# A change to a kernel

A Trainium2 kernel in raw Bass for eight cores. Each change is traced through the code before it is run; then its result is given, and at the end why.

## The inputs

The reference program's inputs, by name, type and shape, before any split over the cores:

~~~text
L0_attn_u: float32 [2, 1024, 128]
L0_attn_in_proj_w: float32 [776, 128]
L0_attn_conv1d_w: float32 [512, 1, 7]
L0_attn_conv1d_b: float32 [512]
L0_attn_dt_bias: float32 [4]
L0_attn_A_log: float32 [4]
L0_attn_D_w: float32 [4, 256]
L0_attn_D_b: float32 [4]
L0_attn_rms_w: float32 [256]
L0_attn_outproj_w: float32 [128, 256]
L0_ffn_ln1_w: float32 [4, 128]
L0_ffn_ln2_w: float32 [4, 128]
L0_ffn_wq: float32 [4, 128, 1024]
L0_ffn_wk: float32 [4, 128, 256]
L0_ffn_wv: float32 [4, 128, 256]
L0_ffn_wo: float32 [4, 1024, 128]
L0_ffn_wr: float32 [4, 128, 8]
L0_ffn_wg: float32 [4, 8, 128, 256]
L0_ffn_wu: float32 [4, 8, 128, 256]
L0_ffn_wd: float32 [4, 8, 256, 128]
~~~

## The kernel

This version passes the check below. Parts that the changes do not touch are left out, as marked.

~~~python
from contextlib import ExitStack
import numpy as np
import concourse.bass as bass
from concourse import mybir
F32 = mybir.dt.float32
F32R = mybir.dt.float32r
BF16 = mybir.dt.bfloat16
U32 = mybir.dt.uint32
ALU = mybir.AluOpType
ACT = mybir.ActivationFunctionType
AX = mybir.AxisListType
CORES = 8
P = 128
BATCH, SEQ, DM = 2, 1024, 128
SHARE = CORES // BATCH
OWN = SEQ // SHARE
OT = OWN // P
NT = SEQ // P
CW = 512
NCH = SEQ // CW
CT = CW // P
SH, SP, SN = 4, 64, 64
DI = SH * SP
TAPS = 7
PAD = TAPS // 2
CONV_ORDER = [0, 3, 1, 2]
CONV_PE = [3, 2]
RMS_EPS = 1e-5
NCHUNK = NT
NV = 2 * NCHUNK
LAYERS, NH, NKV, HD, FF, NE = 4, 16, 4, 64, 256, 8
LAST = LAYERS - 1
REP = NH // NKV
QW = REP * HD
WQKV = QW + P
WLAY = 2 + NE + NKV * HD
THETA, EPS = 10000.0, 1e-5
CLIP = 100.0
ROT = HD // 2
R_PROB, R_STAGE = 4, 3
LAG_RECIP, LAG_T, LAG_SPREAD, LAG_PV, LAG_O, LAG_DOWN = 1, 3, 3, 5, 6, 2
QUADS = [
    (0, 1), (0, 3), (0, 2), (0, 0), (1, 3), (1, 1), (1, 0), (1, 2), (2, 0), (2, 3), (2, 1), (2, 2), (3, 2), (3, 3),
    (3, 0), (3, 1), (0, 5), (0, 6), (0, 4), (0, 7), (1, 7), (1, 4), (1, 6), (1, 5), (2, 7), (2, 6), (2, 5), (2, 4),
    (3, 7), (3, 6), (3, 5), (3, 4),
]
QUADS_LAST = [(0, 0), (1, 0), (0, 1), (1, 1), (2, 0), (2, 1), (3, 1), (3, 0)]
FIRST_HALVES = 2
OWN_QUERIES = {3: (0, 1), 4: (0,), 5: (1,)}
QUERY_SLOTS = 3
BLOCKS = list(dict.fromkeys((g, qt // CT) for g, qt in QUADS))
QKV_GROUPS = [(l, g) for l in range(LAST) for g, _ in BLOCKS] + [(LAST, g) for g in range(NKV)]
START = 71
GAP_LAST, GAP_HALVES, GAP_MOE = 12, 13, 16
POSITIONS = {
    ("qk_split", 0): -65, ("qk_split", 1): -40, ("norm", 0, 0): -14, ("tr", 0, 0): -12,
    ("qk", 0, 0, 0): (-11, 2, 3, 4), ("qk", 0, 2, 0): (-9, 2, 3, 4),
    ("qk", 1, 0, 0): (-8, 2, 5, 6), ("qk", 0, 1, 0): (-6, 2, 3, 4), ("qk_split", 2): -5,
    ("qk", 1, 1, 0): (-4, 2, 4, 5), ("qk", 1, 2, 0): (-2, 2, 3, 4), ("v", 0): 0, ("qk_split", 3): 1,
    ("v", 1): 1, ("norm", 0, 1): 6, ("qk", 2, 0, 0): (6, 5, 8, 9), ("tr", 0, 1): 10,
    ("qk", 2, 1, 0): (15, 2, 8, 9), ("qk", 2, 2, 0): (17, 1, 7, 10), ("qk_split", 4): 22,
    ("wo", 0, 0): 23, ("qk", 3, 0, 0): (26, 4, 9, 10), ("qk", 3, 1, 0): (29, 2, 10, 11),
    ("qk", 3, 2, 0): (34, 2, 8, 9), ("qk_split", 5): 38, ("wo", 1, 0): 38,
    ("qk", 0, 0, 1): (41, 1, 8, 9), ("v", 2): 43, ("qk", 0, 1, 1): (46, 2, 8, 9),
    ("qk", 0, 2, 1): (48, 3, 11, 12), ("v", 3): 51, ("wo", 2, 0): 55, ("qk_split", 6): 57,
    ("qk", 1, 0, 1): (59, 3, 7, 8), ("qk", 1, 1, 1): (63, 2, 4, 5), ("qk", 1, 2, 1): (66, 2, 4, 5),
    ("qk", 2, 0, 1): (69, 3, 4, 6), ("wo", 3, 0): 71, ("norm", 1, 0): 74, ("qk_split", 7): 75,
    ("tr", 1, 0): 76, ("qk", 2, 1, 1): (78, 1, 4, 5), ("rt", 0): 81, ("qk", 2, 2, 1): (82, 1, 5, 6),
    ("wo", 0, 1): 86, ("qk", 3, 0, 1): (95, 1, 4, 5), ("qk", 3, 2, 1): (98, 1, 5, 6),
    ("qk", 3, 1, 1): (99, 1, 4, 5), ("wo", 1, 1): 103, ("gu_split", 0): 108, ("wo", 2, 1): 122,
    ("gu_split", 1): 123, ("wo", 3, 1): 135, ("norm", 1, 1): 136, ("tr", 1, 1): 139, ("rt", 1): 141,
}
POSITIONS_LAST = {
    ("qk_split", 0): -62, ("qk_split", 1): -60, ("norm", 0, 0): -25, ("tr", 0, 0): -22,
    ("qk", 1, 0, 0): (-21, 1, 5, 8), ("qk", 0, 0, 0): (-16, 3, 5, 7), ("selh", 0): -14,
    ("qk", 0, 4, 0): (-12, 2, 4, 5), ("v", 0): -11, ("v", 1): -10, ("selx", 0): -9, ("norm", 0, 1): -8,
    ("qk", 1, 4, 0): (-8, 2, 5, 7), ("tr", 0, 1): -6, ("selh", 1): -4, ("qk", 0, 5, 0): (-3, 2, 4, 5),
    ("v", 2): -2, ("qk", 0, 0, 1): (0, 2, 5, 6), ("qk_split", 2): 3, ("selx", 1): 3,
    ("qk", 1, 0, 1): (4, 1, 4, 7), ("qk", 1, 5, 0): (7, 1, 4, 6), ("qk_split", 3): 8, ("v", 3): 11,
    ("qk", 2, 0, 0): (19, 2, 5, 6), ("qk", 2, 3, 0): (21, 2, 5, 6), ("qk", 3, 0, 0): (23, 2, 3, 4),
    ("qk", 2, 0, 1): (26, 2, 4, 5), ("qk", 3, 3, 0): (28, 1, 3, 4), ("gu_split", 0): 30,
    ("qk", 3, 0, 1): (31, 2, 4, 5), ("wo", 1, 0): 34, ("wo", 0, 0): 36, ("gu_split", 1): 37, ("wo", 2, 0): 47,
    ("wo", 3, 0): 49, ("norm", 1, 0): 50, ("tr", 1, 0): 54, ("rt", 0): 58,
}
POSITIONS_FIRST = {
    ("qk_split", 0): -57, ("norm", 0, 0): -30, ("x1", 1): -26, ("tr", 0, 0): -20,
    ("qk", 0, 0, 0): (-13, 2, 5, 6), ("qk_split", 1): -13, ("qk", 0, 2, 0): (-10, 1, 2, 6),
    ("qk", 0, 1, 0): (-9, 3, 4, 5), ("v", 1): -8, ("qk", 1, 1, 0): (-1, 3, 5, 6), ("qk_split", 2): 0,
    ("qk", 1, 0, 0): (2, 1, 5, 6), ("v", 0): 3, ("qk", 1, 2, 0): (5, 2, 3, 6), ("x1", 0): 6,
    ("qk", 2, 0, 0): (7, 1, 7, 9), ("qk", 2, 1, 0): (15, 1, 7, 8), ("qk", 2, 2, 0): (18, 3, 6, 9),
    ("qk_split", 3): 19, ("qk_split", 4): 20,
}
def make_schedule():
    slots, lags, first = [], {}, []
    def put(main=None):
        slots.append({"main": main, "side": None, "norm": None, "qk_split": None, "gu_split": None})
    for _ in range(START):
        put()
    for l in range(LAYERS):
        if l == LAST:
            for _ in range(GAP_LAST):
                put()
        first.append(len(slots))
        for n, (g, qt) in enumerate(QUADS_LAST if l == LAST else QUADS):
            if l == LAST and n == FIRST_HALVES:
                for _ in range(GAP_HALVES):
                    put()
            nk = (qt + 1) * CT if l == LAST else qt + 1
            for p in range(REP // 2):
                for hh in range(2):
# ... lines 111 to 120 left out
    for _ in range(10):
        put()
    def stand(k, field, what):
        assert slots[k][field] is None, (k, field, slots[k][field], what)
        slots[k][field] = what
# ... lines 126 to 142 left out
SLOTS, LAGS = make_schedule()
NS = len(SLOTS)
def numbered(what):
    found = [(k, what(s)) for k, s in enumerate(SLOTS) if what(s) is not None]
    return {thing: n for n, (_, thing) in enumerate(found)}, [k for k, _ in found]
def of_kind(field, kind):
    return lambda s: s[field] if s[field] and s[field][0] == kind else None
UNIT, UNIT_SLOT = numbered(of_kind("main", "unit"))
GU, GU_SLOT = numbered(of_kind("main", "gu"))
SIDE, SIDE_SLOT = numbered(lambda s: s["side"])
ITEM, ITEM_SLOT = numbered(of_kind("side", "qk"))
WO, WO_SLOT = numbered(of_kind("side", "wo"))
ROUTER, ROUTER_SLOT = numbered(of_kind("side", "rt"))
VALUES, _ = numbered(of_kind("side", "v"))
NORM, NORM_SLOT = numbered(lambda s: s["norm"])
GU_SPLIT, GU_SPLIT_SLOT = numbered(lambda s: s["gu_split"])
QK_SPLIT, QK_SPLIT_SLOT = numbered(lambda s: s["qk_split"])
UNITS, GUS, ITEMS = list(UNIT), list(GU), list(ITEM)
CHUNKS = [(n, part) for n, u in enumerate(UNITS) for part in range(2 if u[6] > CT else 1)]
CHUNK = {c: n for n, c in enumerate(CHUNKS)}
def last_chunk(n):
    return CHUNK.get((n, 1), CHUNK[n, 0])
def place_scores():
    used, places = [-1] * 4, []
    for n, u in enumerate(UNITS):
        sets = [(b,) for b in range(4)] if u[6] <= CT else [(0, 1), (2, 3)]
        banks = min(sets, key=lambda bs: (max(used[b] for b in bs), bs))
        places.append((banks[0], max(used[b] for b in banks)))
        for b in banks:
            used[b] = n
    return places
SCORES = place_scores()
def first_unit(l):
    return sum(u[1] < l for u in UNITS)
def first_gu(l):
    return sum(m[1] < l for m in GUS)
def out_of(n):
    _, l, g, qt, *_ = UNITS[n]
    return WO["wo", l, g, qt // CT if l < LAST else 0]
def tail(events, at, lag):
    return events[at - lag] if 0 <= at - lag < NS else None
def main_at(k, kind):
    m = SLOTS[k]["main"] if 0 <= k < NS else None
    return m if m and m[0] == kind else None
def side_at(k):
    return SLOTS[k]["side"] if 0 <= k < NS else None
def norm_at(k):
    return SLOTS[k]["norm"] if 0 <= k < NS else None
def items_at(k, stage):
    return [ev for ev in ITEMS if ITEM_SLOT[ITEM[ev]] + LAGS[ev][stage] == k]
def tiles_of(l, w, c):
    return OT if l == LAST and w == 1 else CT
def expert_width(l):
    return OWN if l == LAST else CW
def own_cols(what):
    halves = OWN_QUERIES[what]
    return slice(halves[0] * P, (halves[-1] + 1) * P)
def item_width(what):
    return 2 * P * len(OWN_QUERIES[what]) if what in OWN_QUERIES else CW
def query_slot(l, g, c):
    return g % 2 if l == LAST else (l * len(BLOCKS) + BLOCKS.index((g, c))) % QUERY_SLOTS
def qkv_of(ev):
    _, l, g, _, c = ev
    return l * len(BLOCKS) + (g if l == LAST else BLOCKS.index((g, c)))
def block_of(n):
    _, l, g, qt, *_ = UNITS[n]
    return ((l, g) if l == LAST else (l, BLOCKS.index((g, qt // CT)))), query_slot(l, g, qt // CT)
def scores_before(ev):
    _, l, g, what, c = ev
    if what == 0:
        done = [n for n, u in enumerate(UNITS) if u[1] < l and u[2] == g]
    else:
        block = (l, g) if l == LAST else (l, BLOCKS.index((g, c)))
        done = [n for n in range(len(UNITS)) if block_of(n)[0] < block and block_of(n)[1] == query_slot(l, g, c)]
    return done[-1] + 1 if done else 0
def build(nc, u_tok, u_feat, w_in, conv_w, w_scan_out, rope, rope_own, mask_own, select_own, w_attn, w_o, w_layer,
          w_gate_up, w_down, out):
    with ExitStack() as ctx:
        def sb(name, shape, dt=F32):
            return ctx.enter_context(nc.sbuf_tensor(name, shape, dt))
        def sem(name):
            return ctx.enter_context(nc.semaphore(name))
# ... lines 225 to 232 left out
        sin_t = sb("sin_t", [P, SEQ])
        cos_own = sb("cos_own", [P, OWN])
        sin_own = sb("sin_own", [P, OWN])
        own_T = sb("own_T", [P, OWN])
        select = sb("select", [P, CT, P])
        mask_b = sb("mask_b", [P, CW], BF16)
# ... lines 239 to 242 left out
        wo = sb("wo", [P, 2, 2, DM])
# ... lines 244 to 246 left out
        qs = sb("qs", [P, QUERY_SLOTS, REP, CW], F32R)
# ... lines 248 to 263 left out
        R_ROW = 32
# ... lines 265 to 276 left out
        ARENA = 23040
        arena = sb("arena", [P, ARENA])
        at = [0]
# ... lines 280 to 296 left out
        o_t = cut(2, 2, CW)
# ... lines 298 to 300 left out
        SCAN_END = at[0]
# ... lines 302 to 306 left out
        SEQP = SEQ + 2 * PAD
# ... lines 308 to 357 left out
        ps_s = ctx.enter_context(nc.psum_tensor("ps_s", [P, 2, 2 * CW], F32))
        ps_t = ctx.enter_context(nc.psum_tensor("ps_t", [P, 2, CW], F32))
        ps_o = ctx.enter_context(nc.psum_tensor("ps_o", [P, 2, CW], F32))
        def bank(i):
            if i < 4:
                return ps_s[:, i // 2, (i % 2) * CW:(i % 2 + 1) * CW]
            return (ps_t if i < 6 else ps_o)[:, i % 2, :]
        side_bank = bank(7)
        def head_rows(j):
            return ps_o[:, 0, j % 2 * 2 * P:(j % 2 + 1) * 2 * P].rearrange("p (a n) -> p a n", a=2)
        ps_scores = ps_s[:, :, :].rearrange("p a b -> p (a b)")
        def scores_of(n, lo, hi):
            return ps_scores[:, SCORES[n][0] * CW + lo:SCORES[n][0] * CW + hi]
# ... lines 371 to 432 left out
        s_side = sem("s_side")
# ... lines 434 to 474 left out
        block = ctx.enter_context(nc.Block())
        def scan_unit(v):
            c, d = v // 2, v % 2
            return c, d, c if d == 0 else NT - 1 - c
        def c_cols(t, d):
            return c_pad[:, d, t * P + 2 * d:t * P + 2 * d + P]
        def tiles_done(p):
            return slice(CT - 1 - p, CT + 1 + p, 2 * p + 1)
        conv_dve = [(0, 0, CW), (0, CW, CW), (1, 0, CW), (1, CW, CW), (2, 0, CW), (2, 3 * OWN, OWN)]
        conv_pe = [(3, 0, CW), (3, CW, CW), (2, CW, OWN)]
        unt_banks, so_banks = (3, 0, 1, 0), (2, 3, 2, 3)
        def heads(v):
            return v.rearrange("p (h e) -> p h e", h=SH)
        def item_of(buffer, ev):
            _, _, _, what, _ = ev
            place = buffer[:, ITEM[ev] % 2, 0:item_width(what)]
            return place.rearrange("p (a n) -> p a n", a=2) if what in OWN_QUERIES else place
        def item_table(ev, own, full):
            _, _, _, what, c = ev
            if what in OWN_QUERIES:
                return own[:, own_cols(what)].unsqueeze(1).to_broadcast([P, 2, item_width(what) // 2])
            return full[:, c * CW:(c + 1) * CW]
        def times_cosine(engine, ev):
            return engine.tensor_tensor(item_of(ra, ev), item_of(q_sb, ev), item_table(ev, cos_own, cos_t), ALU.mult)
        def times_sine(engine, ev):
            return engine.tensor_tensor(item_of(rb, ev), item_of(rb, ev), item_table(ev, sin_own, sin_t), ALU.mult)
        def high_parts(ev):
            _, l, g, what, c = ev
            b = query_slot(l, g, c)
            if what == 0:
                return [(k_hi[:, g, c * CW:(c + 1) * CW], lambda v: v)]
            top, bottom = slice(0, HD), slice(HD, P)
            if what not in OWN_QUERIES:
                return [(qs[rows, b, 2 * (what - 1) + h, :], lambda v, rows=rows: v[rows])
                        for h, rows in enumerate((top, bottom))]
            return [(qs[rows, b, 2 * pair + h, own_cols(what)], lambda v, rows=rows, pair=pair: v[rows, pair, :])
                    for h, rows in enumerate((top, bottom)) for pair in range(2)]
        def stream(l, w):
            return x_own if (l, w) == (LAST, 1) else x
        def clips_before(l, w, c):
            return NORM[l, w, c] - NCH
        N_RV = 13
        N_VAR = NT
        @block.sync
        def _(sp):
            sp.dma_start(wsm[:, 0:4 * P], w_in[:, 0:4 * P]).then_inc(s_in, 16)
# ... lines 521 to 530 left out
            sp.dma_start(sin_own[:, :], rope_own[1]).then_inc(s_own, 16)
            for n, part in enumerate(mask_parts):
                sp.dma_start(part, mask_own[:, n * OWN:(n + 1) * OWN]).then_inc(s_own, 16)
            def load_qkv(i):
                l, g = QKV_GROUPS[i]
                sp.dma_start(wqkv[:, i % 2, :], w_attn[l * NKV + g]).then_inc(s_wqkv[i % 2], 16)
            def load_wo(n):
                _, l, g, _ = list(WO)[n]
                sp.dma_start(wo[:, n % 2, :, :], w_o[l * NKV + g]).then_inc(s_wo[n % 2], 16)
            def load_layer(l):
                sp.dma_start(wlay[:, l % 2, :], w_layer[l]).then_inc(s_wl[l % 2], 16)
            def load_expert(j):
                sp.dma_start(w_stage[:, j % R_STAGE, :], w_gate_up[j // (NCH * NE) * NE + j % NE])\
                    .then_inc(s_we[j % R_STAGE], 16)
            def load_down(l):
                sp.dma_start(wd[:, :, :], w_down[l]).then_inc(s_wd, 16)
# ... lines 547 to 554 left out
            for k in range(NS):
                ev = side_at(k - 1)
                if ev and ev[0] == "qk":
                    i, w = ITEM[ev], item_width(ev[3])
                    sp.wait_ge(s_sf, SIDE[ev] + 1)
                    for n in range(P // ROT):
                        to, fr = slice(n * ROT, (n + 1) * ROT), slice((n ^ 1) * ROT, ((n ^ 1) + 1) * ROT)
# ... lines 562 to 567 left out
                if ev and ev[0] == "wo" and WO[ev] + 2 < len(WO):
                    sp.wait_ge(s_side, SIDE[ev] + 1)
                    load_wo(WO[ev] + 2)
                if ev and ev[0] == "rt" and ev[2] == NCH - 1 and ev[1] + 2 < LAYERS:
                    sp.wait_ge(s_side, SIDE[ev] + 1)
                    load_layer(ev[1] + 2)
                j = SLOTS[k]["gu_split"]
# ... lines 575 to 588 left out
            def fill(ap, value):
                steps[0] += 1
                pool.memset(ap, value).then_inc(s_cstep, 1)
            def keep(ap, pattern, base, ch, fill_value):
                pool.affine_select(out=ap, in_=ap, compare_op=ALU.is_ge, fill=fill_value, base=base,
                                   pattern=pattern, channel_multiplier=ch).then_inc(s_const, 1)
# ... lines 595 to 620 left out
            def root(n, tiles=slice(0, NT)):
                pool.wait_ge(s_var, n + 1)
                pool.tensor_tensor(rstd[:, tiles], var[:, tiles], neg_half[:, tiles], ALU.pow).then_inc(s_pow, 1)
# ... lines 624 to 654 left out
            def add_expert(m):
                _, l, c, e, _ = GUS[m]
                yi, dst, tiles = m // 2, stream(l, 1), slice(c * CT, c * CT + tiles_of(l, 1, c))
                pool.wait_ge(s_yw, yi + 1)
                if e:
                    pool.wait_ge(s_ya, yi)
                else:
                    pool.wait_ge(s_clip, clips_before(l, 1, c) + 1)
                pool.tensor_tensor(dst[:, tiles, :], dst[:, tiles, :], y_sb[:, yi % 2, 0:tiles_of(l, 1, c), :], ALU.add)\
                    .then_inc(s_ya, 1)
# ... lines 665 to 673 left out
        def _(act):
# ... lines 675 to 687 left out
            def silu(part):
# ... lines 689 to 700 left out
                else:
                    act.wait_ge(s_conv, conv_dve.index(part) + 1)
                    ins = act.activation(xbT[:, j, cols], xbT[:, j, cols], ACT.Silu)
                ins.then_inc(s_silu, 1)
# ... lines 705 to 730 left out
            def skip(t):
                for h in range(SH):
                    ins = act.activation(y[:, t, h * SP:(h + 1) * SP], xb[:, t, h * SP:(h + 1) * SP], ACT.Copy,
                                         scale=d_t[:, t, h:h + 1])
                ins.then_inc(s_yi, 1)
            def tile_squares(p):
                act.wait_ge(s_yr, NT + 2 * p + 2)
                for t in range(NT)[tiles_done(p)]:
                    ins = act.activation(squares[:, t, :], y[:, t, :], ACT.Square, accum_out=ssq[:, t:t + 1])
                ins.then_inc(s_ssq, 1)
# ... lines 741 to 763 left out
            def side_out(ev):
                kind, i = ev[0], SIDE[ev]
                if kind in ("tr", "selh", "x1", "selx", "v", "qk"):
                    act.wait_ge(s_side, i + 1)
                if kind == "tr":
                    _, l, w, c = ev
# ... lines 770 to 787 left out
                if kind == "v":
                    act.activation(v_all[:, 2 * ev[2]:2 * ev[2] + 2, :],
                                   side_bank.rearrange("p (t n) -> p t n", t=2), ACT.Copy).then_inc(s_sf, 1)
                if kind == "qk":
                    n = ITEM[ev]
                    if n >= 2:
                        act.wait_ge(s_rs, n - 1)
                    w = item_width(ev[3])
                    act.activation(q_sb[:, n % 2, 0:w], side_bank[:, 0:w], ACT.Copy).then_inc(s_sf, 1)
            def high(ev):
                act.wait_ge(s_rs, ITEM[ev] + 1)
                if scores_before(ev):
                    act.wait_ge(s_s, scores_before(ev))
                for out_piece, piece in high_parts(ev):
                    ins = act.activation(out_piece, piece(item_of(ra, ev)), ACT.Copy)
                ins.then_inc(s_hi, 1)
            def transposed_out(n):
                quad, p, hh, nk = n // 4 % 2, UNITS[n][4], UNITS[n][5], UNITS[n][6]
                for part in range(2 if nk > CT else 1):
                    ch = CHUNK[n, part]
                    k0, k1 = part * CT, min(nk, part * CT + CT)
                    act.wait_ge(s_t, ch + 1)
                    if n // 4 >= 2:
                        act.wait_ge(s_pv, n // 4 - 1)
                    act.activation(prob_t[:, quad, p, hh, k0:k1, :],
                                   ps_t[:, ch % 2, 0:(k1 - k0) * P].rearrange("p (k n) -> p k n", n=P),
                                   ACT.Copy).then_inc(s_ev, 1)
            def spread_out(j):
                act.wait_ge(s_rt, j + 1)
                if j >= 2:
                    act.wait_ge(s_oe, j - 1)
                act.activation(r_out[:, j % 2, :, :], head_rows(j), ACT.Copy).then_inc(s_rw, 1)
# ... lines 820 to 833 left out
            def gate(m):
                _, l, c, e, fh = GUS[m]
                n = expert_width(l)
                act.wait_ge(s_gu, m + 1)
                if m >= 2:
                    act.wait_ge(s_a, m - 1)
                if m < first_gu(l) + 2:
                    act.wait_ge(s_t, last_chunk(first_unit(l + 1) - R_PROB) + 1)
                act.activation(sg[:, m % 2, 0:n], bank(m % 2 * 2)[:, 0:n], ACT.Silu).then_inc(s_sg, 1)
            def weigh_expert(m):
                _, l, c, e, _ = GUS[m]
                yi = m // 2
                act.wait_ge(s_dn, yi + 1)
                act.wait_ge(s_rv, (ROUTER["rt", l, c] + 1) * N_RV)
                if yi >= 2:
                    act.wait_ge(s_ya, yi - 1)
# ... lines 850 to 855 left out
            def router_exp(ev):
                _, l, c = ev
                tiles = slice(c * CT, c * CT + tiles_of(l, 1, c))
                act.wait_ge(s_rv, ROUTER[ev] * N_RV + 1)
                act.activation(pe_[:, tiles, :], pe_[:, tiles, :], ACT.Exp).then_inc(s_re, 1)
            def qk_high(i):
                act.wait_ge(s_wqkv[i % 2], 16 * (i // 2 + 1))
                done = [ev for ev in ITEMS if qkv_of(ev) == i - 2]
                if done:
                    act.wait_ge(s_side, SIDE[done[-1]] + 1)
                act.activation(wqk_hi[:, i % 2, 0:QW], wqkv[:, i % 2, 0:QW], ACT.Copy)
                act.activation(wqk_hi[:, i % 2, QW:], wqkv[:, i % 2, QW:], ACT.Copy, scale=HD ** -0.5).then_inc(s_qhi, 1)
            def expert_high(j):
                act.wait_ge(s_we[j % R_STAGE], 16 * (j // R_STAGE + 1))
                if j >= 2:
                    act.wait_ge(s_gu, 2 * (j - 1))
                act.activation(wg_hi[:, j % 2, :], w_stage[:, j % R_STAGE, :], ACT.Copy).then_inc(s_ghi, 1)
# ... lines 873 to 901 left out
        def _(dve):
            vs = [0]
            def step(ins):
                vs[0] += 1
                ins.then_inc(s_vs, 1)
                dve.wait_ge(s_vs, vs[0])
# ... lines 908 to 910 left out
            def convolve(*parts):
                for j, _, _ in parts:
                    dve.wait_ge(s_pje, CONV_ORDER.index(j) * NCH + NCH)
                for k in range(TAPS):
                    for j, col, n in parts:
# ... lines 916 to 968 left out
            def own_products(v):
                return bank(4 + v % 2).rearrange("p (a q e) -> p a q e", a=2, q=4)[:, :, 0:4:3, :]
            def by_pairs(ap):
                return ap.rearrange("p (a b e) -> p a b e", a=2, b=2)
# ... lines 973 to 998 left out
            def tile_variances(p):
                dve.wait_ge(s_ssq, p + 1)
                dve.tensor_scalar(var[:, tiles_done(p)], ssq[:, tiles_done(p)], 1.0 / DI, RMS_EPS, ALU.mult, ALU.add)\
                    .then_inc(s_var, 1)
            def gated(p):
                dve.wait_ge(s_pow, p + 1)
                dve.wait_ge(s_zs, NT // 2)
                for t in range(NT)[tiles_done(p)]:
                    ins = dve.scalar_tensor_tensor(out=y[:, t, :], in0=y[:, t, :], scalar=rstd[:, t:t + 1],
                                                   in1=gates[:, t, :], op0=ALU.mult, op1=ALU.mult)
                ins.then_inc(s_un, 1)
# ... lines 1010 to 1033 left out
            def moments(src, tiles):
                for t in range(NT)[tiles]:
                    step(dve.bn_stats(bn[:, t % 2, :], src[:, t, :]))
                    step(dve.bn_aggr(mean_var[:, t, :], bn[:, t % 2, :]))
                dve.tensor_scalar(var[:, tiles], mean_var[:, tiles, 1], EPS, None, ALU.add).then_inc(s_var, 1)
            def normalise(src, t):
                return dve.tensor_scalar(src[:, t, :], src[:, t, :], mean_var[:, t, 0:1], rstd[:, t:t + 1],
                                         ALU.subtract, ALU.mult)
# ... lines 1042 to 1056 left out
            def clip(src, tiles):
                clips[0] += 1
                dve.tensor_scalar(src[:, tiles, :], src[:, tiles, :], -CLIP, CLIP, ALU.max, ALU.min)\
                    .then_inc(s_clip, 1)
                dve.wait_ge(s_clip, clips[0])
            def norm_squares(l, w, c):
                src, n, q = stream(l, w), tiles_of(l, w, c), NORM[l, w, c]
                tiles = slice(c * CT, c * CT + n)
                if w:
                    dve.wait_ge(s_sf, SIDE["wo", l, NKV - 1, c] + 1)
                elif l:
                    dve.wait_ge(s_ya, GU["gu", l - 1, c, NE - 1, 1] // 2 + 1)
                if l or w:
                    clip(src, tiles)
                if q >= 1:
                    before = [i for ev, i in SIDE.items() if ev[0] in ("tr", "selh") and SIDE_SLOT[i] < NORM_SLOT[q]]
                    dve.wait_ge(s_side, before[-1] + 1)
                for t in range(n):
                    ins = dve.tensor_tensor_reduce(out=hn[:, t, :], in0=src[:, c * CT + t, :], in1=src[:, c * CT + t, :],
# ... lines 1076 to 1080 left out
            def norm_scale(l, w, c):
                src, n, q = stream(l, w), tiles_of(l, w, c), NORM[l, w, c]
                tiles = slice(c * CT, c * CT + n)
                dve.wait_ge(s_pow, N_VAR + q + 1)
                dve.tensor_tensor(hn[:, 0:n, :], src[:, tiles, :],
                                  rstd[:, tiles].unsqueeze(2).to_broadcast([P, n, DM]), ALU.mult).then_inc(s_hn, 1)
            def side_add(ev):
                _, l, g, c = ev
                dst, n = stream(l, 1), tiles_of(l, 1, c)
                dve.wait_ge(s_side, SIDE[ev] + 1)
                tiles = slice(c * CT, c * CT + n)
                dve.tensor_tensor(dst[:, tiles, :], side_bank[:, 0:n * P].rearrange("p (t d) -> p t d", t=n),
                                  dst[:, tiles, :], ALU.add).then_inc(s_sf, 1)
            def norm_low(ev):
                kind, i = ev[0], SIDE[ev]
                dve.wait_ge(s_sf, i + 1)
                if kind == "tr":
                    _, l, w, c = ev
                    cols = slice(c * CW, c * CW + tiles_of(l, w, c) * P)
                    dve.tensor_tensor(h_lo[:, cols], hT[:, cols], h_hi[:, cols].bitcast(F32), ALU.subtract)\
                        .then_inc(s_hl, 1)
                else:
                    cols = slice(ev[1] * P, (ev[1] + 1) * P)
                    dve.tensor_tensor(own_lo[:, cols], own_T[:, cols], own_hi[:, cols].bitcast(F32), ALU.subtract)\
                        .then_inc(s_ol, 1)
            def multiply(ev):
                i = ITEM[ev]
                dve.wait_ge(s_sf, SIDE[ev] + 1)
                if i >= 2:
                    dve.wait_ge(s_lo, i - 1)
                times_cosine(dve, ev).then_inc(s_rc, 1)
            def rotate(ev):
                i = ITEM[ev]
                dve.wait_ge(s_swap[i % 2], 64 * (i // 2 + 1))
                times_sine(dve, ev).then_inc(s_rp, 1)
                dve.wait_ge(s_rc, i + 1)
                dve.wait_ge(s_rp, i + 1)
                dve.tensor_tensor(item_of(ra, ev), item_of(ra, ev), item_of(rb, ev), ALU.add).then_inc(s_rs, 1)
            def low(ev):
                _, l, g, what, c = ev
                cols, b = slice(c * CW, (c + 1) * CW), query_slot(l, g, c)
                dve.wait_ge(s_hi, ITEM[ev] + 1)
                if what == 0:
                    ins = dve.tensor_tensor(k_lo[:, g, cols], item_of(ra, ev), k_hi[:, g, cols].bitcast(F32), ALU.subtract)
                else:
                    for p in range(2) if what in OWN_QUERIES else (what - 1,):
                        src = item_of(ra, ev)[:, p, :] if what in OWN_QUERIES else item_of(ra, ev)
                        dst = own_cols(what) if what in OWN_QUERIES else slice(0, CW)
                        for h in range(2):
                            own, other = slice(h * HD, (h + 1) * HD), slice((1 - h) * HD, (2 - h) * HD)
                            ins = dve.tensor_tensor(qs[other, b, 2 * p + h, dst], src[own],
                                                    qs[own, b, 2 * p + h, dst].bitcast(F32), ALU.subtract)
                ins.then_inc(s_lo, 1)
            def maximum(n):
                dve.wait_ge(s_s, n + 1)
                dve.tensor_reduce(negmax[:, n % R_ROW:n % R_ROW + 1], scores_of(n, 0, UNITS[n][6] * P), AX.X, ALU.max,
                                  negate=True).then_inc(s_m, 1)
            def row_recips(j):
                dve.wait_ge(s_e, 4 * j + 4)
                col = 4 * j % R_ROW
                if j >= 1:
                    dve.wait_ge(s_rt, j)
                dve.reciprocal(rrow[:, 0:4], rowsum[:, col:col + 4]).then_inc(s_r, 1)
                dve.wait_ge(s_r, j + 1)
                dve.tensor_copy(r_wide[:, :].rearrange("p (h d) -> p h d", d=HD),
                                rrow[:, 0:4].unsqueeze(2).to_broadcast([P, 4, HD])).then_inc(s_w, 1)
            def quad_out(n):
                j = n // 4
                ring, col = out_of(n) % 2, UNITS[n][3] % CT * P
                dve.wait_ge(s_rw, j + 1)
                dve.wait_ge(s_pv, j + 1)
                if out_of(n) >= 2:
                    dve.wait_ge(s_side, SIDE[list(WO)[out_of(n) - 2]] + 1)
                dve.tensor_tensor(o_t[:, ring, :, col:col + P],
                                  head_rows(j), r_out[:, j % 2, :, :], ALU.mult).then_inc(s_oe, 1)
            def half(m):
                _, l, c, e, fh = GUS[m]
                n, yi = expert_width(l), m // 2
                dve.wait_ge(s_sg, m + 1)
                if yi >= 2:
                    dve.wait_ge(s_dn, yi - 1)
                if m < first_gu(l) + 4:
                    dve.wait_ge(s_t, last_chunk(first_unit(l + 1) - R_PROB + 1 + yi % 2) + 1)
                dve.tensor_tensor(a_t[:, yi % 2, fh, 0:n], sg[:, m % 2, 0:n], bank(m % 2 * 2 + 1)[:, 0:n], ALU.mult)\
                    .then_inc(s_a, 1)
            def router_first(ev):
                _, l, c = ev
                n = tiles_of(l, 1, c)
                tiles, i = slice(c * CT, c * CT + n), ROUTER[ev]
                logits = side_bank[:, 0:n * NE].rearrange("p (t e) -> p t e", e=NE)
                dve.wait_ge(s_side, SIDE[ev] + 1)
                dve.tensor_reduce(r1[:, tiles], logits, AX.X, ALU.max).then_inc(s_rmax, 1)
                dve.wait_ge(s_rmax, i + 1)
                dve.tensor_tensor(pe_[:, tiles, :], logits, r1[:, tiles].unsqueeze(2).to_broadcast([P, n, NE]),
                                  ALU.subtract).then_inc(s_rv, 1)
                dve.wait_ge(s_rv, i * N_RV + 1)
                dve.sem_inc(s_sf, 1)
# ... lines 1178 to 1182 left out
                def rstep(ins, alone=False):
                    rv[0] += 1
                    ins.then_inc(s_rv, 1)
                    dve.wait_ge(s_rv, i * N_RV + rv[0])
                    if alone:
                        dve.sem_inc(s_alone, 1)
                def wide(ap, m):
                    return ap.unsqueeze(2).to_broadcast([P, n, m])
# ... lines 1191 to 1214 left out
            def qk_low(i):
                dve.wait_ge(s_qhi, i + 1)
                dve.tensor_tensor(wqk_lo[:, i % 2, 0:QW], wqkv[:, i % 2, 0:QW], wqk_hi[:, i % 2, 0:QW].bitcast(F32),
                                  ALU.subtract)
                dve.scalar_tensor_tensor(out=wqk_lo[:, i % 2, QW:], in0=wqkv[:, i % 2, QW:], scalar=HD ** -0.5,
                                         in1=wqk_hi[:, i % 2, QW:].bitcast(F32), op0=ALU.mult, op1=ALU.subtract)\
                    .then_inc(s_qlo, 1)
            def expert_low(j):
                dve.wait_ge(s_ghi, j + 1)
                dve.tensor_tensor(wg_lo[:, j % 2, :], w_stage[:, j % R_STAGE, :], wg_hi[:, j % 2, :].bitcast(F32),
                                  ALU.subtract).then_inc(s_glo, 1)
            for k in range(NS):
# ... lines 1227 to 1259 left out
                if SLOTS[k]["qk_split"] is not None:
                    qk_low(SLOTS[k]["qk_split"])
            dve.wait_ge(s_ya, len(GUS) // 2)
            clip(x_own, slice(0, OT))
            step(dve.tensor_tensor(x_own[:, :, :], x_own[:, :, :], x1_own[:, :, :], ALU.add))
            moments(x_own, slice(0, OT))
            dve.wait_ge(s_pow, N_VAR + len(NORM) + 1)
            for t in range(OT):
                normalise(x_own, t).then_inc(s_fin, 1)
        @block.tensor
        def _(pe):
# ... lines 1271 to 1292 left out
            def convolve(i):
                j, col, n = conv_pe[i]
                for k in range(TAPS):
                    ins = pe.matmul(bank(4 + i)[:, 0:n], diag[j][:, k, :], proj[:, j, col + k:col + k + n],
                                    start=(k == 0), stop=(k == TAPS - 1))
                ins.then_inc(s_cpe, 1)
# ... lines 1299 to 1323 left out
            ins.then_inc(s_dd, 1)
            pe.wait_ge(s_silu, len(conv_dve) + len(conv_pe))
            pe.wait_ge(s_zs, NT // 2)
            pe.wait_ge(s_rlo, 1)
# ... lines 1328 to 1337 left out
            def decays(v):
                c, d, t = scan_unit(v)
                if v >= 2:
                    pe.wait_ge(s_dec, v - 1)
                    pe.wait_ge(s_mix, v - 1)
                pe.matmul(bank(v % 2), unit_rows[:, v:v + 1].to_broadcast([P, P]),
                          cum_heads.rearrange("p h t -> p (h t)"), start=True, stop=False)
                pe.matmul(bank(v % 2), ident_b[:, :], order_b[:, d, :].unsqueeze(1).to_broadcast([P, SH, P]),
                          start=False, stop=True)
                pe.matmul(bank(2 + v % 2)[:, 0:P], xbT[:, 2, t * P:(t + 1) * P], c_cols(t, d),
                          start=True, stop=True).then_inc(s_eg, 1)
# ... lines 1349 to 1374 left out
            def transpose_gated(p):
                pe.wait_ge(s_un, p + 1)
                if p >= 2:
                    pe.wait_ge(s_une, p - 1)
                for k, t in enumerate(range(NT)[tiles_done(p)]):
                    for j in range(2):
                        ins = pe.transpose(bank(unt_banks[p])[:, (k * 2 + j) * P:(k * 2 + j + 1) * P],
                                           y[:, t, j * P:(j + 1) * P], ident[:, :])
                ins.then_inc(s_unt, 1)
            for p in range(NT // 2 + 1):
                if p < NT // 2:
                    transpose_gated(p)
                if p >= 1:
# ... lines 1388 to 1394 left out
                    ins.then_inc(s_so, 1)
            def split_product(dst, w_hi, w_lo, hi, lo):
                pe.matmul(dst, w_hi, hi, start=True, stop=False)
                pe.matmul(dst, w_hi, lo, start=False, stop=False)
                return pe.matmul(dst, w_lo, hi, start=False, stop=True)
            def fill_side(ev):
# ... lines 1401 to 1417 left out
                if kind == "v":
                    _, l, i2 = ev
                    pe.wait_ge(s_hh, NORM[l, 0, i2 * 2 // CT] + 1)
                    for k in range(2):
                        t = 2 * i2 + k
                        ins = pe.matmul(side_bank[:, k * 256:(k + 1) * 256], hT[:, t * P:(t + 1) * P],
                                        wlay[:, l % 2, 2 + NE:WLAY], start=True, stop=True)
                if kind == "qk":
                    _, l, g, what, c = ev
                    b = qkv_of(ev) % 2
                    pe.wait_ge(s_qlo, qkv_of(ev) + 1)
                    if what in OWN_QUERIES:
                        cols, n = own_cols(what), item_width(what) // 2
                        pe.wait_ge(s_ol, cols.stop // P)
                        for p in range(2):
                            ins = split_product(side_bank[:, p * n:(p + 1) * n], wqk_hi[:, b, p * P:(p + 1) * P],
                                                wqk_lo[:, b, p * P:(p + 1) * P], own_hi[:, cols], own_lo[:, cols])
                    else:
                        pe.wait_ge(s_hl, NORM[l, 0, c] + 1)
                        col = QW if what == 0 else (what - 1) * P
                        cols = slice(c * CW, (c + 1) * CW)
                        ins = split_product(side_bank, wqk_hi[:, b, col:col + P], wqk_lo[:, b, col:col + P],
                                            h_hi[:, cols], h_lo[:, cols])
                if kind == "wo":
                    _, l, g, c = ev
                    n = WO[ev]
                    pe.wait_ge(s_wo[n % 2], 16 * (n // 2 + 1))
                    pe.wait_ge(s_oe, max(m for m in range(len(UNITS)) if out_of(m) == n) // 4 + 1)
                    for t in range(tiles_of(l, 1, c)):
                        for p in range(2):
                            ins = pe.matmul(side_bank[:, t * P:(t + 1) * P], o_t[:, n % 2, p, t * P:(t + 1) * P],
                                            wo[:, n % 2, p, :], start=(p == 0), stop=(p == 1))
                if kind == "rt":
                    _, l, c = ev
                    pe.wait_ge(s_hh, NORM[l, 1, c] + 1)
                    for t in range(tiles_of(l, 1, c)):
                        col = (c * CT + t) * P
                        ins = pe.matmul(side_bank[:, t * NE:(t + 1) * NE], hT[:, col:col + P],
                                        wlay[:, l % 2, 2:2 + NE], start=True, stop=True)
                ins.then_inc(s_side, 1)
            def scores(n):
                _, l, g, qt, p, hh, nk = UNITS[n]
                c = qt // CT if l < LAST else 0
                if l < LAST:
                    need = [ITEM["qk", l, g, 0, c], ITEM["qk", l, g, 1 + p, c]]
                else:
                    need = [ITEM["qk", l, g, 0, qt]] + [
                        ITEM["qk", l, g, what, 0] for what, halves in OWN_QUERIES.items()
                        if qt in halves and ("qk", l, g, what, 0) in ITEM]
                assert all(ITEM_SLOT[i] + LAGS[ITEMS[i]][2] < UNIT_SLOT[n] for i in need), (UNITS[n], need)
                pe.wait_ge(s_lo, max(need) + 1)
                before = SCORES[n][1]
                if before >= 0:
                    pe.wait_ge(s_e, before + 1)
                if l > 0 and before < first_unit(l):
                    pe.wait_ge(s_a, first_gu(l) - (SCORES[n][0] < 2 and nk <= CT))
                if l == LAST:
                    pe.wait_ge(s_mask, 1)
                q = qs[:, query_slot(l, g, c), 2 * p + hh, qt % CT * P:(qt % CT + 1) * P]
                for k0 in range(0, nk, CT):
                    w = max(min(nk - k0, CT), 2) * P
                    dst = scores_of(n, k0 * P, k0 * P + w)
                    pe.matmul(dst, q, k_hi[:, g, k0 * P:k0 * P + w], start=True, stop=False)
                    last = k0 + CT >= nk
                    ins = pe.matmul(dst, q, k_lo[:, g, k0 * P:k0 * P + w], start=False, stop=not last)
                    if last:
                        cols, mask = ((k0 * P, k0 * P + w), mask_b)
                        if l < LAST:
                            cols, mask = (qt * P, (qt + 1) * P), causal_b
                        ins = pe.matmul(scores_of(n, *cols), ident_b[:, :], mask[:, :], start=False, stop=True)
                ins.then_inc(s_s, 1)
            def transposes(n):
                l, nk = UNITS[n][1], UNITS[n][6]
                pe.wait_ge(s_e, n + 1)
                for part in range(2 if nk > CT else 1):
# ... lines 1493 to 1495 left out
                    if l > 0 and ch < CHUNK[first_unit(l), 0] + 2:
                        pe.wait_ge(s_yw, first_gu(l) // 2)
                    for k in range(part * CT, min(nk, part * CT + CT)):
                        ins = pe.transpose(ps_t[:, ch % 2, k % CT * P:(k % CT + 1) * P],
                                           prob[:, n % R_PROB, k * P:(k + 1) * P], ident[:, :])
                    ins.then_inc(s_t, 1)
            def spread(j):
                pe.wait_ge(s_w, j + 1)
                if j >= 1:
                    pe.wait_ge(s_oe, j)
                for p in range(2):
                    ins = pe.transpose(head_rows(j)[:, p, :], r_wide[:, p * P:(p + 1) * P],
                                       ident[:, :])
                ins.then_inc(s_rt, 1)
            def times_values(n):
# ... lines 1511 to 1513 left out
                pe.wait_ge(s_rw, j + 1)
                pe.wait_ge(s_sf, SIDE["v", l, (nk - 1) // 2] + 1)
                for kt in range(nk):
                    for hh in range(2):
# ... lines 1518 to 1573 left out
def layouts(a, core):
# ... lines 1575 to 1585 left out
    rms = a["L0_attn_rms_w"].reshape(2, P).T
    def rows(v):
        return np.broadcast_to(v[None], (P, v.size))
    small = np.concatenate([cw, cb, rms, rows(a["L0_attn_dt_bias"]), rows(a["L0_attn_dt_bias"]),
                            rows(a["L0_attn_A_log"]), rows(a["L0_attn_A_log"]), rows(a["L0_attn_D_b"]),
                            np.tile(np.eye(SH, dtype=np.float32), (P // SH, 1)),
                            np.tile(np.repeat(np.eye(NV, dtype=np.float32), SH, axis=0), (2, 1))], axis=1)
# ... lines 1593 to 1618 left out
def kernel(**inputs):
    import concourse.bacc as bacc
    from concourse.bass_utils import run_bass_kernel_spmd
    a = {k: np.asarray(v) for k, v in inputs.items()}
    maps = [{n: np.ascontiguousarray(v) for n, v in layouts(a, core).items()} for core in range(CORES)]
    nc = bacc.Bacc("TRN2", target_bir_lowering=False, num_devices=CORES)
    aps = {n: nc.dram_tensor(n, v.shape, F32, kind="ExternalInput").ap() for n, v in maps[0].items()}
    out = nc.dram_tensor("out", (P, OT, DM), F32, kind="ExternalOutput").ap()
    build(nc, out=out, **aps)
    r = run_bass_kernel_spmd(nc, maps, core_ids=list(range(CORES)))
    each = np.stack([r.results[core]["out"] for core in range(CORES)]).reshape(BATCH, SHARE, P, OT, DM)
    return each.transpose(0, 3, 2, 1, 4).reshape(BATCH, SEQ, DM)
~~~

## The check

Each version is built for the chip and then run in the instruction-level simulator with its race detector on. The run must end, and the outputs must be finite and agree with the reference within bounds. A version can fail by a data race, a semaphore race, a deadlock, NaN or inf, wrong values, a read of memory that it has not written, or a refusal by the build. The simulator fills memory that was never written with NaN and refuses most reads of bytes that still belong to an earlier tile.

## Change 1, to the kernel above

~~~diff
--- before.py
+++ after.py
@@ -44,14 +44,14 @@
     (3, 0), (3, 1), (0, 5), (0, 6), (0, 4), (0, 7), (1, 7), (1, 4), (1, 6), (1, 5), (2, 7), (2, 6), (2, 5), (2, 4),
     (3, 7), (3, 6), (3, 5), (3, 4),
 ]
-QUADS_LAST = [(0, 0), (1, 0), (0, 1), (1, 1), (2, 0), (2, 1), (3, 1), (3, 0)]
-FIRST_HALVES = 2
+QUADS_LAST = [(0, 0), (1, 0), (2, 0), (3, 0), (0, 1), (1, 1), (2, 1), (3, 1)]
+FIRST_HALVES = 4
 OWN_QUERIES = {3: (0, 1), 4: (0,), 5: (1,)}
 QUERY_SLOTS = 3
 BLOCKS = list(dict.fromkeys((g, qt // CT) for g, qt in QUADS))
 QKV_GROUPS = [(l, g) for l in range(LAST) for g, _ in BLOCKS] + [(LAST, g) for g in range(NKV)]
 START = 71
-GAP_LAST, GAP_HALVES, GAP_MOE = 12, 13, 16
+GAP_LAST, GAP_HALVES, GAP_MOE = 12, 5, 16
 POSITIONS = {
     ("qk_split", 0): -65, ("qk_split", 1): -40, ("norm", 0, 0): -14, ("tr", 0, 0): -12,
     ("qk", 0, 0, 0): (-11, 2, 3, 4), ("qk", 0, 2, 0): (-9, 2, 3, 4),
@@ -75,12 +75,12 @@
     ("qk", 1, 0, 0): (-21, 1, 5, 8), ("qk", 0, 0, 0): (-16, 3, 5, 7), ("selh", 0): -14,
     ("qk", 0, 4, 0): (-12, 2, 4, 5), ("v", 0): -11, ("v", 1): -10, ("selx", 0): -9, ("norm", 0, 1): -8,
     ("qk", 1, 4, 0): (-8, 2, 5, 7), ("tr", 0, 1): -6, ("selh", 1): -4, ("qk", 0, 5, 0): (-3, 2, 4, 5),
-    ("v", 2): -2, ("qk", 0, 0, 1): (0, 2, 5, 6), ("qk_split", 2): 3, ("selx", 1): 3,
-    ("qk", 1, 0, 1): (4, 1, 4, 7), ("qk", 1, 5, 0): (7, 1, 4, 6), ("qk_split", 3): 8, ("v", 3): 11,
-    ("qk", 2, 0, 0): (19, 2, 5, 6), ("qk", 2, 3, 0): (21, 2, 5, 6), ("qk", 3, 0, 0): (23, 2, 3, 4),
-    ("qk", 2, 0, 1): (26, 2, 4, 5), ("qk", 3, 3, 0): (28, 1, 3, 4), ("gu_split", 0): 30,
-    ("qk", 3, 0, 1): (31, 2, 4, 5), ("wo", 1, 0): 34, ("wo", 0, 0): 36, ("gu_split", 1): 37, ("wo", 2, 0): 47,
-    ("wo", 3, 0): 49, ("norm", 1, 0): 50, ("tr", 1, 0): 54, ("rt", 0): 58,
+    ("v", 2): -2, ("qk", 0, 0, 1): (0, 2, 5, 6), ("qk_split", 2): 1, ("qk", 2, 0, 0): (2, 2, 4, 5),
+    ("qk", 2, 3, 0): (3, 2, 3, 4), ("qk", 1, 5, 0): (5, 1, 4, 5), ("qk", 1, 0, 1): (6, 2, 4, 5), ("qk_split", 3): 7,
+    ("qk", 3, 0, 0): (8, 1, 2, 3), ("qk", 3, 3, 0): (9, 1, 2, 2), ("selx", 1): 11, ("v", 3): 12,
+    ("qk", 2, 0, 1): (14, 2, 4, 5), ("qk", 3, 0, 1): (16, 2, 4, 5), ("gu_split", 0): 20,
+    ("gu_split", 1): 30, ("wo", 0, 0): 32, ("wo", 1, 0): 36, ("wo", 2, 0): 40,
+    ("wo", 3, 0): 44, ("norm", 1, 0): 45, ("tr", 1, 0): 47, ("rt", 0): 50,
 }
 POSITIONS_FIRST = {
     ("qk_split", 0): -57, ("norm", 0, 0): -30, ("x1", 1): -26, ("tr", 0, 0): -20,
@@ -179,6 +179,9 @@
 def out_of(n):
     _, l, g, qt, *_ = UNITS[n]
     return WO["wo", l, g, qt // CT if l < LAST else 0]
+def out_place(n):
+    _, l, g, qt, *_ = UNITS[n]
+    return (g % 2, own_half(g) + qt * P) if l == LAST else (out_of(n) % 2, qt % CT * P)
 def tail(events, at, lag):
     return events[at - lag] if 0 <= at - lag < NS else None
 def main_at(k, kind):
@@ -194,9 +197,11 @@
     return OT if l == LAST and w == 1 else CT
 def expert_width(l):
     return OWN if l == LAST else CW
-def own_cols(what):
+def own_cols(what, at=0):
     halves = OWN_QUERIES[what]
-    return slice(halves[0] * P, (halves[-1] + 1) * P)
+    return slice(at + halves[0] * P, at + (halves[-1] + 1) * P)
+def own_half(g):
+    return g // 2 * OWN
 def item_width(what):
     return 2 * P * len(OWN_QUERIES[what]) if what in OWN_QUERIES else CW
 def query_slot(l, g, c):
@@ -211,8 +216,10 @@
     _, l, g, what, c = ev
     if what == 0:
         done = [n for n, u in enumerate(UNITS) if u[1] < l and u[2] == g]
+    elif l == LAST:
+        done = [n for n, u in enumerate(UNITS) if u[1] < l]
     else:
-        block = (l, g) if l == LAST else (l, BLOCKS.index((g, c)))
+        block = (l, BLOCKS.index((g, c)))
         done = [n for n in range(len(UNITS)) if block_of(n)[0] < block and block_of(n)[1] == query_slot(l, g, c)]
     return done[-1] + 1 if done else 0
 def build(nc, u_tok, u_feat, w_in, conv_w, w_scan_out, rope, rope_own, mask_own, select_own, w_attn, w_o, w_layer,
@@ -507,7 +514,7 @@
             if what not in OWN_QUERIES:
                 return [(qs[rows, b, 2 * (what - 1) + h, :], lambda v, rows=rows: v[rows])
                         for h, rows in enumerate((top, bottom))]
-            return [(qs[rows, b, 2 * pair + h, own_cols(what)], lambda v, rows=rows, pair=pair: v[rows, pair, :])
+            return [(qs[rows, b, 2 * pair + h, own_cols(what, own_half(g))], lambda v, rows=rows, pair=pair: v[rows, pair, :])
                     for h, rows in enumerate((top, bottom)) for pair in range(2)]
         def stream(l, w):
             return x_own if (l, w) == (LAST, 1) else x
@@ -1125,7 +1132,7 @@
                 else:
                     for p in range(2) if what in OWN_QUERIES else (what - 1,):
                         src = item_of(ra, ev)[:, p, :] if what in OWN_QUERIES else item_of(ra, ev)
-                        dst = own_cols(what) if what in OWN_QUERIES else slice(0, CW)
+                        dst = own_cols(what, own_half(g)) if what in OWN_QUERIES else slice(0, CW)
                         for h in range(2):
                             own, other = slice(h * HD, (h + 1) * HD), slice((1 - h) * HD, (2 - h) * HD)
                             ins = dve.tensor_tensor(qs[other, b, 2 * p + h, dst], src[own],
@@ -1146,11 +1153,11 @@
                                 rrow[:, 0:4].unsqueeze(2).to_broadcast([P, 4, HD])).then_inc(s_w, 1)
             def quad_out(n):
                 j = n // 4
-                ring, col = out_of(n) % 2, UNITS[n][3] % CT * P
+                ring, col = out_place(n)
                 dve.wait_ge(s_rw, j + 1)
                 dve.wait_ge(s_pv, j + 1)
                 if out_of(n) >= 2:
-                    dve.wait_ge(s_side, SIDE[list(WO)[out_of(n) - 2]] + 1)
+                    dve.wait_ge(s_side, SIDE[list(WO)[min(out_of(n) - 2, len(WO) - NKV - 1)]] + 1)
                 dve.tensor_tensor(o_t[:, ring, :, col:col + P],
                                   head_rows(j), r_out[:, j % 2, :, :], ALU.mult).then_inc(s_oe, 1)
             def half(m):
@@ -1443,9 +1450,11 @@
                     n = WO[ev]
                     pe.wait_ge(s_wo[n % 2], 16 * (n // 2 + 1))
                     pe.wait_ge(s_oe, max(m for m in range(len(UNITS)) if out_of(m) == n) // 4 + 1)
+                    ring, at = (g % 2, own_half(g)) if l == LAST else (n % 2, 0)
                     for t in range(tiles_of(l, 1, c)):
                         for p in range(2):
-                            ins = pe.matmul(side_bank[:, t * P:(t + 1) * P], o_t[:, n % 2, p, t * P:(t + 1) * P],
+                            ins = pe.matmul(side_bank[:, t * P:(t + 1) * P],
+                                            o_t[:, ring, p, at + t * P:at + (t + 1) * P],
                                             wo[:, n % 2, p, :], start=(p == 0), stop=(p == 1))
                 if kind == "rt":
                     _, l, c = ev
@@ -1473,7 +1482,8 @@
                     pe.wait_ge(s_a, first_gu(l) - (SCORES[n][0] < 2 and nk <= CT))
                 if l == LAST:
                     pe.wait_ge(s_mask, 1)
-                q = qs[:, query_slot(l, g, c), 2 * p + hh, qt % CT * P:(qt % CT + 1) * P]
+                col = own_half(g) + qt * P if l == LAST else qt % CT * P
+                q = qs[:, query_slot(l, g, c), 2 * p + hh, col:col + P]
                 for k0 in range(0, nk, CT):
                     w = max(min(nk - k0, CT), 2) * P
                     dst = scores_of(n, k0 * P, k0 * P + w)
~~~

### Trace

1. Hunks in order.
- `QUADS_LAST`, `FIRST_HALVES = 4`, `GAP_HALVES` 5: the last layer does the first query half of all four groups, then the second halves.
- `POSITIONS_LAST`: new slots and lags for side work, splits, norm and router.
- `out_place`: the ring and column in `o_t` for a quad.
- `own_cols(what, at)` and `own_half(g)`: columns 0 or 256 of `qs`.
- `scores_before`: last-layer queries wait for all units of earlier layers (`s_s`).
- `high_parts` and `low`: write `qs` at the shifted columns.
- `quad_out`: the ring comes from `out_place`; the `s_side` wait index is capped.
- `wo` fill: reads `o_t` at the new ring and column.
- `scores`: reads `qs` at the new column.

2. Query storage. `query_slot` gives `g % 2` and `own_half` gives `g // 2 * OWN`, so groups 0 to 3 take (slot 0, 0:256), (1, 0:256), (0, 256:512), (1, 256:512). For g = 2, what = 3, the write is 256:512. The scores for qt = 1 read 256+128 = 384 to 512. The places are disjoint and lie within CW = 512. Operand widths are unchanged, since `at` shifts both ends. Write and read agree.

3. Reuse of `qs` from layer 2. `done = [n for n, u in enumerate(UNITS) if u[1] < l]` makes the wait `s_s >= first_unit(3)`. Every unit of layer 2 has then read its queries. This covers all four places, and within the layer no place is written twice.

4. Output ring. Does `quad_out` overwrite data that an old projection still reads? `min(out_of(n) - 2, len(WO) - NKV - 1)` never goes past the last projection of layer 2. For g = 0 and 1 it names the last two projections of layer 2, and for g = 2 and 3 the very last. Ring 0 was last read by WO index len−6 and ring 1 by len−5. New g = 0 has index len−4 and waits for len−6, which is ring 0; g = 1 waits for len−5. Groups 2 and 3 come later in their columns. The projection reads `o_t[:, ring, p, at + t * P:...]` with t = 0, 1, ending at 512 at most. That matches the writes, and `s_oe` is awaited up to the second half's quad.

5. Unit slots. The assignment is left out in `make_schedule`. The old table fits one slot per unit: old quad (3,1) would start at 37, and its last need ends at 31+5 = 36. On that reading the new first halves stand at 0–3, 4–7, 8–11, 12–15, then a gap 16–20, and the second halves at 21–36. The assert in `scores` wants low-stage slots before the units.
- Group 0: 2... correction: what = 4 ends at −7 and the keys at −9, both before 0.
- Group 1: −13 and −1, before 4.
- Group 2: 2+5 = 7 and 3+4 = 7, before 8.
- Group 3: 8+3 = 11 and 9+2 = 11, before 12.
- Second halves: 2 and 6 before 21; 10 and 11 before 25; 19 before 29; 21 before 33.

The assert holds, and no side slot is used twice.

6. Weight splits. `qk_high` for group 2 waits for the last item of group 0, at slot 0; its split is at 1. Group 3's split is at 7, after group 1's last item at 6. Items follow at 2 and 8. No cycle is visible here.

7. The item pipeline has two buffers, `ITEM[ev] % 2`, for `ra`, `rb` and `q_sb`. The last layer's items in slot order, as (group, what, c): (1,0,0) −21, (0,0,0) −16, (0,4,0) −12, (1,4,0) −8, (0,5,0) −3, (0,0,1) 0, (2,0,0) 2, (2,3,0) 3, (1,5,0) 5, (1,0,1) 6, (3,0,0) 8, (3,3,0) 9, (2,0,1) 14, (3,0,1) 16. The three stage slots are non-decreasing throughout, so counts by item index stay in order.

8. What does `multiply` wait for? `if i >= 2: dve.wait_ge(s_lo, i - 1)`: the low parts of items up to i−2. `low` runs on the same VectorE queue and does `ins.then_inc(s_lo, 1)`. The Trainium skill's PSUM page calls that engine's queue strict FIFO, so `multiply(i)` issued before `low(i-2)` can never be released.

9. Where does `multiply` stand? The VectorE slot loop is left out. Three lags exist, and `items_at(k, stage)` serves them; index 2 is the low part by the assert in `scores`. `multiply` at a fixed slot + 1 is excluded: in the passing middle layers item 48 follows two after item 41, whose low slot is 41+9 = 50, and slot 49 would already hang. At the first lag it would be 48+3 = 51, after 50. So the natural reading is `multiply` no later than the first lag, with `rotate` and `low` at or after it.

10. Passing tables under that rule, first-lag slot against the low slot two items back: item −4: −2 against −2; item 34: 36 against 36; item 99: 100 against 100; old last layer, item 23: 25 against 25; first layer, item 7: 8 against 8. These bind with equality, and the neighbours checked, such as 66 (68 against 67) and old 28 (29 against 27), keep the rule too. It looks like a real limit, with `low` ahead of `multiply` within a slot.

11. New table, same comparison.
- (2,0,0): 2+2 = 4 against (0,5,0) at −3+5 = 2. Kept.
- (2,3,0): 3+2 = 5 against (0,0,1) at 0+6 = 6. Broken.
- (1,5,0): 5+1 = 6 against (2,0,0) at 7. Broken.
- (1,0,1): 8 against 7. Kept.
- (3,0,0): 9 against (1,5,0) at 10. Broken.
- (3,3,0): 10 against (1,0,1) at 11. Broken.
- (2,0,1): 16 against 11. Kept.

The first break: at slot 5 VectorE waits for the `s_lo` increment of item (0,0,1), which stands behind it at slot 6. Nothing else in the printed code increments `s_lo`. `rotate` cannot help, since it waits on `s_rc` from `multiply`.

12. Could another placement save it? If `multiply` ran at the second lag, the slots would be 6 against 6, 9 against 7, 10 against 10 and 11 against 11, all allowed. That would leave the first lag without a printed VectorE use. `times_cosine(engine, ev)` takes an engine, so an unseen GpSimd user is conceivable; the printed `multiply` uses `dve`. This stays the remaining doubt.

13. Remaining places. The projections at 32, 36, 40, 44 follow second halves that end at 24, 28, 32, 36 plus `LAG_O` 6. The norm at 45 waits for the last `side_add`; the transpose at +2 has a precedent at 74/76, and the router at +3 a tighter one, +2, at 139/141. `v` 3 at 12 precedes the second halves. Nothing fails there.

14. Weighing. Addressing and cross-layer waits hold. The fault that would be met first is VectorE waiting on its own later `low` of item (0,0,1), the same on every schedule if the first lag drives `multiply`. The forecast is a deadlock, with the unseen slot loop as the uncertainty.

Verdict before the run: it deadlocks (chance of passing: 20 in 100).

### Result

The version deadlocked.

~~~text
DeadlockException: Deadlock detected!
simulate(): machine quiescent with 9 timeline(s) still parked — deadlock:
  Core 0: DVE waits for an instruction of its own.
  Core 0: DVE is stuck at I-10185 (TensorTensor, kernel.py:505): s_lo (Sem186) is 77 and must be >= 78. DVE I-10199 (TensorTensor, kernel.py:1131) would add 1, but comes 8 instructions after this wait, on the same engine; 8 more instructions would add to it.
  Core 0: ACT is stuck at I-5945 (Activation, kernel.py:803): s_rs (Sem184) is 78 and must be >= 79. DVE I-10190 (TensorTensor, kernel.py:1125) would add 1, but comes 3 instructions after I-10185, where DVE is stuck; 7 more instructions would add to it.
  Core 0: PL is stuck at I-1019 (TensorTensor, kernel.py:630): s_var (Sem153) is 22 and must be >= 23. DVE I-10412 (TensorScalarPtr, kernel.py:1087) would add 1, but comes 132 instructions after I-10185, where DVE is stuck; 1 more instruction would add to it.
  Core 0: PE is stuck at I-19916 (EventSemaphore, just before kernel.py:1404): s_sf (Sem163) is 144 and must be >= 145. ACT I-5945 (Activation, kernel.py:803) would add 1, but ACT is stuck at it; 13 more instructions would add to it.
  Core 0: SP is stuck at I-684 (DMACopy, kernel.py:569): s_sf (Sem163) is 144 and must be >= 145. ACT I-5945 (Activation, kernel.py:803) would add 1, but ACT is stuck at it; 13 more instructions would 
~~~

## Trying a fix

Step 11 found this fault. Core 0's DVE wait for `s_lo` 78 is `multiply` of item 79, (2, 3, 0); its counter, `low` of item 77, (0, 0, 1), comes 8 instructions later. Every item's first-lag slot must reach the third-lag slot two items back, so the slots and lags need mending.

~~~diff
--- before.py
+++ after.py
@@ -76,7 +76,7 @@
     ("qk", 0, 4, 0): (-12, 2, 4, 5), ("v", 0): -11, ("v", 1): -10, ("selx", 0): -9, ("norm", 0, 1): -8,
     ("qk", 1, 4, 0): (-8, 2, 5, 7), ("tr", 0, 1): -6, ("selh", 1): -4, ("qk", 0, 5, 0): (-3, 2, 4, 5),
-    ("v", 2): -2, ("qk", 0, 0, 1): (0, 2, 5, 6), ("qk_split", 2): 1, ("qk", 2, 0, 0): (2, 2, 4, 5),
-    ("qk", 2, 3, 0): (3, 2, 3, 4), ("qk", 1, 5, 0): (5, 1, 4, 5), ("qk", 1, 0, 1): (6, 2, 4, 5), ("qk_split", 3): 7,
-    ("qk", 3, 0, 0): (8, 1, 2, 3), ("qk", 3, 3, 0): (9, 1, 2, 2), ("selx", 1): 11, ("v", 3): 12,
+    ("v", 2): -2, ("qk", 0, 0, 1): (0, 2, 4, 5), ("qk_split", 2): 1, ("qk", 2, 0, 0): (2, 2, 3, 4),
+    ("qk", 2, 3, 0): (3, 2, 3, 4), ("qk", 1, 5, 0): (4, 2, 3, 4), ("qk", 1, 0, 1): (5, 2, 3, 4), ("qk_split", 3): 6,
+    ("qk", 3, 0, 0): (7, 1, 2, 3), ("qk", 3, 3, 0): (8, 1, 2, 3), ("selx", 1): 11, ("v", 3): 12,
     ("qk", 2, 0, 1): (14, 2, 4, 5), ("qk", 3, 0, 1): (16, 2, 4, 5), ("gu_split", 0): 20,
     ("gu_split", 1): 30, ("wo", 0, 0): 32, ("wo", 1, 0): 36, ("wo", 2, 0): 40,
~~~

From (0, 0, 1) to (3, 3, 0), first lags now fall at 2, 4, 5, 6, 7, 8, 9 and third lags at 5, 6, 7, 8, 9, 10, 11. Each `multiply` meets the `low` two items back, some in the same slot, as the passing tables allow. Side slots stay distinct, and split 3 stays between its neighbours. The risk is an unseen order within a slot, or a later fault in the projections or router that the first one hid. Chance of passing: 78 in 100.

The patched version passed the check.

The run confirms that the new slots and lags let every `s_lo` wait be met and that the check finds no second fault behind the first; the patched version was not run on a chip. It cures the fault and keeps the change's quad order and query places. It gives up some distance between item stages. That `low` precedes `multiply` within a slot, on which five pairs rest, is inferred from passing tables, as the slot loop is left out. No hunk was tested alone.

## Why change 1 failed

A wait on an in-order engine can be met by that engine's own increment only if the increment comes first in its queue. The rule comes from the code and the message, with the Trainium skill's PSUM page on strict FIFO queues. Before the change the lags protected the wait: each checked first-lag slot was no earlier than the low slot two items back. By that rule a chip would hang too (not run).

The trace in hindsight. The forecast was right. Steps 8 and 11 decided it, and both hold. Steps 9 and 10 inferred the left-out VectorE loop from passing lags, and step 5 assumed the unit slots of the left-out scheduler. The result settles step 12's doubt: `multiply` is on VectorE, and it stands ahead of that low part. Step 11's three other broken pairs, 6 against 7, 9 against 10 and 10 against 11, were never reached; the patched version has none of them.

To carry over. When a schedule table of a software-pipelined kernel changes, compare the slot of each buffer-reuse wait with the slot of the increment that it counts (here that of two items back), if both stand on one in-order engine queue. Where the two slots are equal, the order of the code within the slot decides.
